# Three half-precision parts instead of two for the 32-wide tables in the dense graph-convolution products

A Trainium2 kernel in raw Bass, reviewed for correctness before it was run.

## The reference

~~~python
import numpy as np
import jax
import jax.numpy as jnp
def _softmax(x, axis=-1):
    return jax.nn.softmax(x, axis=axis)
def _gelu(x):
    return jax.nn.gelu(x, approximate=True)
def _silu(x):
    return jax.nn.silu(x)
def _sigmoid(x):
    return jax.nn.sigmoid(x)
def _layernorm(x, axis=-1, eps=1e-05):
    m = jnp.mean(x, axis=axis, keepdims=True)
    v = jnp.var(x, axis=axis, keepdims=True)
    return (x - m) / jnp.sqrt(v + eps)
def _scatter_add(tgt, idx, src, axis=0):
    return tgt.at[idx].add(src)
def _segment_sum(src, seg, n):
    return jax.ops.segment_sum(src, seg, n)
kernel_name = 'mk_gnn_resnorm_d4_gnn_r8_3fb17f'
def setup_inputs(seed: int=0):
    np.random.seed(seed)
    _w = jnp.asarray
    def _rec_inputs():
        import jax
        import jax.numpy as jnp
        _gk = jax.random.key(seed)
        x = -0.0005121 + 1.001 * jax.random.normal(jax.random.fold_in(_gk, 1), (6250, 64), jnp.float32)
        _s = jax.random.randint(jax.random.fold_in(_gk, 2), (100000,), 0, 6250, jnp.int32)
        _d = jax.random.randint(jax.random.fold_in(_gk, 3), (100000,), 0, 6250, jnp.int32)
        _loop = jnp.arange(6250, dtype=jnp.int32)
        src = jnp.concatenate([_s, _d, _loop])
        dst = jnp.concatenate([_d, _s, _loop])
        _o = jnp.argsort(dst, stable=True)
        src = src[_o]
        dst = dst[_o]
        edge_attr_64 = -6.74381e-05 + 0.999835 * jax.random.normal(jax.random.fold_in(_gk, 12), (206250, 64), jnp.float32)
        return (x, src, dst, edge_attr_64)
    x, src, dst, edge_attr_64 = _rec_inputs()
    def _L0_gnn_setup():
        import jax, jax.numpy as jnp
        import numpy as np
        N_NODES = 6250
        N_EDGES = 156250
        D_NODE = 64
        D_EDGE = 64
        M_OUT = 64
        U_OUT = 64
        key = jax.random.key(seed)
        k1, k2, k3, k4, k5, k6 = jax.random.split(key, 6)
        H = jax.random.normal(k1, (N_NODES, D_NODE), dtype=jnp.float32)
        Xe = jax.random.normal(k2, (N_EDGES, D_EDGE), dtype=jnp.float32)
        id_Xe = jax.random.randint(k3, (2, N_EDGES), 0, N_NODES, dtype=jnp.int64)
        M_W = jax.random.normal(k4, (M_OUT, D_NODE + D_EDGE), dtype=jnp.float32) * 0.05
        M_b = jnp.zeros((M_OUT,), dtype=jnp.float32)
        U_W = jax.random.normal(k5, (U_OUT, D_NODE + M_OUT), dtype=jnp.float32) * 0.05
        U_b = jnp.zeros((U_OUT,), dtype=jnp.float32)
        return {'H': H, 'Xe': Xe, 'id_Xe': id_Xe, 'M_W': M_W, 'M_b': M_b, 'U_W': U_W, 'U_b': U_b}
    _L0_gnn_all = _L0_gnn_setup()
    _L0_gnn_in = {k: v for k, v in _L0_gnn_all.items() if k in ('M_W', 'M_b', 'U_W', 'U_b')}
    del _L0_gnn_all
    def _L1_gnn_setup():
        import jax, jax.numpy as jnp
        import numpy as np
        N_NODES = 12500
        N_EDGES = 125000
        F_IN = 64
        F_HID = 32
        def gcn_conv(x, W, b, src, dst, n):
            h = x @ W
            ones = jnp.ones(src.shape[0], dtype=h.dtype)
            deg = jax.ops.segment_sum(ones, dst, num_segments=n) + 1.0
            dis = jax.lax.rsqrt(deg)
            norm = dis[src] * dis[dst]
            agg = jax.ops.segment_sum(h[src] * norm[:, None], dst, num_segments=n)
            agg = agg + h * (dis * dis)[:, None]
            return agg + b
        key = jax.random.key(seed)
        k = jax.random.split(key, 6)
        x = jax.random.normal(k[0], (N_NODES, F_IN), dtype=jnp.float32)
        edge_index = jax.random.randint(k[1], (2, N_EDGES), 0, N_NODES, dtype=jnp.int32)
        W1 = jax.random.normal(k[2], (F_IN, F_HID), dtype=jnp.float32) / np.sqrt(F_IN)
        b1 = jax.random.normal(k[3], (F_HID,), dtype=jnp.float32) * 0.01
        W2 = jax.random.normal(k[4], (F_HID, F_IN), dtype=jnp.float32) / np.sqrt(F_HID)
        b2 = jax.random.normal(k[5], (F_IN,), dtype=jnp.float32) * 0.01
        return {'x': x, 'edge_index': edge_index, 'W1': W1, 'b1': b1, 'W2': W2, 'b2': b2}
    _L1_gnn_all = _L1_gnn_setup()
    _L1_gnn_in = {k: v for k, v in _L1_gnn_all.items() if k in ('W1', 'b1', 'W2', 'b2')}
    del _L1_gnn_all
    def _L2_gnn_setup():
        import jax, jax.numpy as jnp
        import numpy as np
        N_NODES = 12500
        N_EDGES = 200000
        H, D = (4, 16)
        DE = 16
        DIN_N = 64
        DIN_E = 64
        key = jax.random.key(seed)
        ks = jax.random.split(key, 9)
        return {'inputs_node': jax.random.normal(ks[0], (N_NODES, DIN_N), dtype=jnp.float32), 'inputs_edge': jax.random.normal(ks[1], (N_EDGES, DIN_E), dtype=jnp.float32), 'src': jax.random.randint(ks[2], (N_EDGES,), 0, N_NODES, dtype=jnp.int32), 'dst': jax.random.randint(ks[3], (N_EDGES,), 0, N_NODES, dtype=jnp.int32), 'W_node': jax.random.normal(ks[4], (DIN_N, H * D), dtype=jnp.float32) * (1.0 / np.sqrt(DIN_N)), 'W_edge': jax.random.normal(ks[5], (DIN_E, H * DE), dtype=jnp.float32) * (1.0 / np.sqrt(DIN_E)), 'attn_query': jax.random.normal(ks[6], (H, D), dtype=jnp.float32) * (1.0 / np.sqrt(D)), 'attn_key': jax.random.normal(ks[7], (H, D), dtype=jnp.float32) * (1.0 / np.sqrt(D)), 'attn_edge': jax.random.normal(ks[8], (H, DE), dtype=jnp.float32) * (1.0 / np.sqrt(DE)), 'bias': jnp.zeros((H * D,), dtype=jnp.float32)}
    _L2_gnn_all = _L2_gnn_setup()
    _L2_gnn_in = {k: v for k, v in _L2_gnn_all.items() if k in ('W_node', 'W_edge', 'attn_query', 'attn_key', 'attn_edge', 'bias')}
    del _L2_gnn_all
    def _L3_gnn_setup():
        import jax, jax.numpy as jnp
        import numpy as np
        N = 12500
        E = 150000
        D = 64
        EPS = 1e-05
        def gcn_conv(x, src, dst, W, b):
            xw = x @ W
            deg = jnp.zeros((x.shape[0],), x.dtype).at[dst].add(1.0) + 1.0
            dinv = jax.lax.rsqrt(deg)
            norm = dinv[src] * dinv[dst]
            agg = jnp.zeros_like(xw).at[dst].add(norm[:, None] * xw[src])
            agg = agg + (dinv * dinv)[:, None] * xw
            return agg + b
        def batchnorm(x, gamma, beta):
            mu = x.mean(axis=0)
            var = x.var(axis=0)
            return gamma * (x - mu) * jax.lax.rsqrt(var + EPS) + beta
        key = jax.random.key(seed)
        ks = jax.random.split(key, 5)
        x = jax.random.normal(ks[0], (N, D), dtype=jnp.float32)
        edge_index = jax.random.randint(ks[1], (2, E), 0, N, dtype=jnp.int32)
        W1 = jax.random.normal(ks[2], (D, D), dtype=jnp.float32) * (1.0 / np.sqrt(D))
        W2 = jax.random.normal(ks[3], (D, D), dtype=jnp.float32) * (1.0 / np.sqrt(D))
        return {'x': x, 'edge_index': edge_index, 'W1': W1, 'b1': jnp.zeros((D,), jnp.float32), 'gamma1': jnp.ones((D,), jnp.float32), 'beta1': jnp.zeros((D,), jnp.float32), 'W2': W2, 'b2': jnp.zeros((D,), jnp.float32), 'gamma2': jnp.ones((D,), jnp.float32), 'beta2': jnp.zeros((D,), jnp.float32)}
    _L3_gnn_all = _L3_gnn_setup()
    _L3_gnn_in = {k: v for k, v in _L3_gnn_all.items() if k in ('W1', 'b1', 'gamma1', 'beta1', 'W2', 'b2', 'gamma2', 'beta2')}
    del _L3_gnn_all
    return {'x': x, 'src': src, 'dst': dst, 'edge_attr_64': edge_attr_64, 'L0_gnn_M_W': _L0_gnn_in['M_W'], 'L0_gnn_M_b': _L0_gnn_in['M_b'], 'L0_gnn_U_W': _L0_gnn_in['U_W'], 'L0_gnn_U_b': _L0_gnn_in['U_b'], 'L1_gnn_W1': _L1_gnn_in['W1'], 'L1_gnn_b1': _L1_gnn_in['b1'], 'L1_gnn_W2': _L1_gnn_in['W2'], 'L1_gnn_b2': _L1_gnn_in['b2'], 'L2_gnn_W_node': _L2_gnn_in['W_node'], 'L2_gnn_W_edge': _L2_gnn_in['W_edge'], 'L2_gnn_attn_query': _L2_gnn_in['attn_query'], 'L2_gnn_attn_key': _L2_gnn_in['attn_key'], 'L2_gnn_attn_edge': _L2_gnn_in['attn_edge'], 'L2_gnn_bias': _L2_gnn_in['bias'], 'L3_gnn_W1': _L3_gnn_in['W1'], 'L3_gnn_b1': _L3_gnn_in['b1'], 'L3_gnn_gamma1': _L3_gnn_in['gamma1'], 'L3_gnn_beta1': _L3_gnn_in['beta1'], 'L3_gnn_W2': _L3_gnn_in['W2'], 'L3_gnn_b2': _L3_gnn_in['b2'], 'L3_gnn_gamma2': _L3_gnn_in['gamma2'], 'L3_gnn_beta2': _L3_gnn_in['beta2']}
def reference(x, src, dst, edge_attr_64, L0_gnn_M_W, L0_gnn_M_b, L0_gnn_U_W, L0_gnn_U_b, L1_gnn_W1, L1_gnn_b1, L1_gnn_W2, L1_gnn_b2, L2_gnn_W_node, L2_gnn_W_edge, L2_gnn_attn_query, L2_gnn_attn_key, L2_gnn_attn_edge, L2_gnn_bias, L3_gnn_W1, L3_gnn_b1, L3_gnn_gamma1, L3_gnn_beta1, L3_gnn_W2, L3_gnn_b2, L3_gnn_gamma2, L3_gnn_beta2):
    import jax
    import jax.numpy as jnp
    def _L0_gnn_ref(H, Xe, id_Xe, M_W, M_b, U_W, U_b):
        import jax, jax.numpy as jnp
        import numpy as np
        N_NODES = 6250
        N_EDGES = 156250
        D_NODE = 64
        D_EDGE = 64
        M_OUT = 64
        U_OUT = 64
        features = H[id_Xe[0]]
        M_in = jnp.concatenate([features, Xe], axis=1)
        Y = jax.nn.relu(M_in @ M_W.T + M_b)
        Z = jax.ops.segment_sum(Y, id_Xe[1], num_segments=H.shape[0])
        U_in = jnp.concatenate([H, Z], axis=1)
        H_next = jax.nn.relu(U_in @ U_W.T + U_b)
        return H_next
    def _L1_gnn_ref(x, edge_index, W1, b1, W2, b2):
        import jax, jax.numpy as jnp
        import numpy as np
        N_NODES = 12500
        N_EDGES = 125000
        F_IN = 64
        F_HID = 32
        def gcn_conv(x, W, b, src, dst, n):
            h = x @ W
            ones = jnp.ones(src.shape[0], dtype=h.dtype)
            deg = jax.ops.segment_sum(ones, dst, num_segments=n) + 1.0
            dis = jax.lax.rsqrt(deg)
            norm = dis[src] * dis[dst]
            agg = jax.ops.segment_sum(h[src] * norm[:, None], dst, num_segments=n)
            agg = agg + h * (dis * dis)[:, None]
            return agg + b
        src, dst = (edge_index[0], edge_index[1])
        n = x.shape[0]
        h = jax.nn.relu(gcn_conv(x, W1, b1, src, dst, n))
        return gcn_conv(h, W2, b2, src, dst, n)
    def _L2_gnn_ref(inputs_node, inputs_edge, src, dst, W_node, W_edge, attn_query, attn_key, attn_edge, bias):
        import jax, jax.numpy as jnp
        import numpy as np
        N_NODES = 12500
        N_EDGES = 200000
        H, D = (4, 16)
        DE = 16
        DIN_N = 64
        DIN_E = 64
        n = inputs_node.shape[0]
        hn = (inputs_node @ W_node).reshape(n, H, D)
        he = (inputs_edge @ W_edge).reshape(-1, H, DE)
        w_q = jnp.einsum('nhd,hd->nh', hn, attn_query)
        w_k = jnp.einsum('nhd,hd->nh', hn, attn_key)
        w_e = jnp.einsum('ehd,hd->eh', he, attn_edge)
        logits = jax.nn.leaky_relu(w_k[src] + w_q[dst] + w_e, negative_slope=0.01)
        seg_max = jax.ops.segment_max(logits, dst, num_segments=n)
        seg_max = jnp.where(jnp.isfinite(seg_max), seg_max, 0.0)
        ex = jnp.exp(logits - seg_max[dst])
        denom = jax.ops.segment_sum(ex, dst, num_segments=n)
        attn = ex / denom[dst]
        msg = hn[src] * attn[:, :, None]
        out = jax.ops.segment_sum(msg, dst, num_segments=n)
        out = out.reshape(n, H * D) + bias
        out = out + inputs_node
        return out
    def _L3_gnn_ref(x, edge_index, W1, b1, gamma1, beta1, W2, b2, gamma2, beta2):
        import jax, jax.numpy as jnp
        import numpy as np
        N = 12500
        E = 150000
        D = 64
        EPS = 1e-05
        def gcn_conv(x, src, dst, W, b):
            xw = x @ W
            deg = jnp.zeros((x.shape[0],), x.dtype).at[dst].add(1.0) + 1.0
            dinv = jax.lax.rsqrt(deg)
            norm = dinv[src] * dinv[dst]
            agg = jnp.zeros_like(xw).at[dst].add(norm[:, None] * xw[src])
            agg = agg + (dinv * dinv)[:, None] * xw
            return agg + b
        def batchnorm(x, gamma, beta):
            mu = x.mean(axis=0)
            var = x.var(axis=0)
            return gamma * (x - mu) * jax.lax.rsqrt(var + EPS) + beta
        src, dst = (edge_index[0], edge_index[1])
        h = gcn_conv(x, src, dst, W1, b1)
        h = jax.nn.leaky_relu(batchnorm(h, gamma1, beta1), 0.01)
        h = gcn_conv(h, src, dst, W2, b2)
        h = jax.nn.leaky_relu(batchnorm(h, gamma2, beta2), 0.01)
        return h
    edge_index = jnp.stack([src, dst])
    x = _layernorm(x + _L0_gnn_ref(x, edge_attr_64, edge_index, L0_gnn_M_W, L0_gnn_M_b, L0_gnn_U_W, L0_gnn_U_b), axis=-1)
    x = _layernorm(x + _L1_gnn_ref(x, edge_index, L1_gnn_W1, L1_gnn_b1, L1_gnn_W2, L1_gnn_b2), axis=-1)
    x = _layernorm(x + _L2_gnn_ref(x, edge_attr_64, src, dst, L2_gnn_W_node, L2_gnn_W_edge, L2_gnn_attn_query, L2_gnn_attn_key, L2_gnn_attn_edge, L2_gnn_bias), axis=-1)
    x = _layernorm(x + _L3_gnn_ref(x, edge_index, L3_gnn_W1, L3_gnn_b1, L3_gnn_gamma1, L3_gnn_beta1, L3_gnn_W2, L3_gnn_b2, L3_gnn_gamma2, L3_gnn_beta2), axis=-1)
    return x
_drawn_inputs = setup_inputs
def setup_inputs(seed=0):
    import zlib
    import numpy as np
    out = dict(_drawn_inputs(seed))
    spreads = {'L0_gnn_M_b': (0.0, 0.1),
     'L0_gnn_U_b': (0.0, 0.268),
     'L2_gnn_bias': (0.0, 0.1),
     'L3_gnn_b1': (0.0, 0.8),
     'L3_gnn_gamma1': (1.0, 0.2),
     'L3_gnn_beta1': (0.0, 0.1),
     'L3_gnn_b2': (0.0, 0.8),
     'L3_gnn_gamma2': (1.0, 0.2),
     'L3_gnn_beta2': (0.0, 0.1)}
    factors = {'L1_gnn_b1': 8.0, 'L1_gnn_b2': 5.483}
    for name, (base, spread) in spreads.items():
        noise = np.random.default_rng([zlib.crc32(name.encode()), seed]).standard_normal(out[name].shape)
        drawn = base * np.exp(spread * noise) if base else spread * noise
        out[name] = jnp.asarray(drawn.astype(out[name].dtype))
    for name, factor in factors.items():
        out[name] = (out[name] * factor).astype(out[name].dtype)
    return out
~~~

## The kernel before

This version passed the check below.

Parts that the change does not touch are left out, as marked.

~~~python
import concourse.bass as bass
from concourse import mybir
from contextlib import ExitStack
F32 = mybir.dt.float32
BF16 = mybir.dt.bfloat16
F16 = mybir.dt.float16
F8 = mybir.dt.float8e4
I32 = mybir.dt.int32
ALU = mybir.AluOpType
ACT = mybir.ActivationFunctionType
AX = mybir.AxisListType.X
P = 125
D = 64
HEADS = 4
HD = D // HEADS
BIG = 1.0e30
GROUP = 3
BANK = 512
U = 22
BUFS = 3
PAIRS = U // 2
EPS = 1e-5
WIN = 5
STEP = 25
WIN_EDGES = 2 * P
WINS = P // WIN
PEAK = 16384.0
MAX_COUNT = 15
ABUFS = 5
HIST_CHUNKS = 21
FIRST_BLOCK = 24
FLAG_AT = 0.5
HC = 10
HSTEPS = 8
AW = HD + 1
ROW2 = HEADS * AW
def gnn_kernel(nc, a, out):
    N, E = a["x"].shape[0], a["src"].shape[0]
    B, J = N // P, E // P
    CHUNKS = J // U
    WGROUPS = N // (WIN * P)
    ITER = CHUNKS // BUFS
    ABLOCKS = CHUNKS - FIRST_BLOCK
# ... lines 44 to 46 left out
    with ctx:
        def sb(name, shape, dt=F32):
            return ctx.enter_context(nc.sbuf_tensor(name, shape, dt))
        sems = {}
        def S(name):
            if name not in sems:
                sems[name] = ctx.enter_context(nc.semaphore(name))
            return sems[name]
        def dram(name, shape):
            return nc.dram_tensor(name, shape, F32, kind="Internal").ap()
        adjacency = nc.dram_tensor("adjacency", [ABLOCKS, P, B * P // 2], BF16, kind="Internal").ap()
        SEGS = P // STEP
        WROWS = E // P * SEGS + 2 * SEGS
        FILLERS = (WROWS // SEGS + 1) * P - STEP - E
# ... lines 61 to 63 left out
        start_node = nc.dram_tensor("start_node", [N, 1], I32, kind="Internal").ap()
        tables = [dram(f"table{r}", [N, w]) for r, w in enumerate((D, 32, 32, ROW2, D, D))]
        sums = [dram(f"sums{r}", [E, w]) for r, w in enumerate((D, 32, 32, ROW2 + HEADS, D, D))]
        query_table = dram("query_table", [N, HEADS])
# ... lines 68 to 70 left out
        edge_logit = sb("edge_logit", [P, J, HEADS])
        big = sb("big", [P, J * HEADS])
        spare = sb("spare", [128, N])
        cross_sel = spare[0:P, :]
        X = sb("X", [P, B, D])
        Tflat = sb("Tflat", [P, B * (D + 2 * HEADS)])
        Zflat = sb("Zflat", [P, B * (ROW2 + HEADS)])
        tmpf = sb("tmpf", [P, B * (ROW2 + HEADS + 1)])
        idx = [sb(f"idx{k}", [P, U], I32) for k in range(BUFS)]
        gath_all = sb("gath_all", [P, BUFS * U * ROW2])
# ... lines 81 to 96 left out
        WG = sb("WG", [128, 128])
        WE = sb("WE", [128, 2 * (D + HEADS)])
        WU = sb("WU", [128, D])
        WN = sb("WN", [128, 2 * (D + 2 * HEADS)])
# ... lines 101 to 110 left out
        cum = sb("cum", [P, B])
        nt = sb("nt", [P, 4, D])
        endI = sb("endI", [P, B], I32)
        startnI = sb("startnI", [P, B], I32)
# ... lines 115 to 137 left out
        bnd = keys_all[:, 2 * HEADS * U:2 * HEADS * U + ROW2 + HEADS + 1]
        bmax = sb("bmax", [P, 3, HEADS])
        xe = [big[:, k * U * D:(k + 1) * U * D] for k in range(BUFS)]
        o = BUFS * U * D
        hotP, hotB = [], []
        for n in range(2):
            hotP.append(big[:, o:o + HC * P // 2].bitcast(BF16).rearrange("p (j n) -> p j n", j=HC))
            o += HC * P // 2
            hotB.append(big[:, o:o + HC * B // 2].bitcast(BF16).rearrange("p (j n) -> p j n", j=HC))
            o += HC * B // 2
        assert o <= J * HEADS and HC % 2 == 0 and HSTEPS % 2 == 0
        XZ = big[:, 0:B * 2 * D].rearrange("p (b f) -> p b f", b=B)
        query = big[:, :].rearrange("p (j h) -> p j h", h=HEADS)
        dstI = Zflat[:, 0:J].bitcast(I32)
        JH = HIST_CHUNKS * HSTEPS * HC
        dstF = Zflat[:, JH:JH + J]
        node_half = Zflat[:, 0:JH].bitcast(BF16)
        pnode, bnode = node_half[:, 0:JH], node_half[:, JH:2 * JH]
        RAW = 4 * P
        raw = [t[:, n * RAW:(n + 1) * RAW].rearrange("p (c j v) -> p c j v", c=2, j=P)
               for t, count in ((Tflat, 7), (tmpf, WGROUPS - 7)) for n in range(count)]
        raw_flat = [t[:, n * RAW:(n + 1) * RAW] for t, count in ((Tflat, 7), (tmpf, WGROUPS - 7)) for n in range(count)]
        keys = Zflat[:, 0:(ABLOCKS + 1) * WINS * 2].bitcast(BF16)
        edge_rec = Tflat[:, 0:2 * J].rearrange("p (j v) -> p j v", v=2)
        AB4 = B * P // 4 + 1
        ablock_space = [spare[0:P, n * AB4:(n + 1) * AB4] for n in range(BUFS)]
        ablock = [t.bitcast(F8)[:, 0:B * P].rearrange("p (b d) -> p b d", b=B) for t in ablock_space]
        junk = tmpf[:, 0:AB4].bitcast(F8)[:, 0:B * P].rearrange("p (b d) -> p b d", b=B)
        WK = WIN * B + P
        HOTS = 8
        winhot = [Tflat[:, n * WK:(n + 1) * WK].bitcast(BF16) for n in range(HOTS + 1)]
        assert BUFS * AB4 <= N and (HOTS + 1) * WK <= B * (D + 2 * HEADS) and WINS % HOTS == 1
        abuf_space = [values[:, 0:AB4], factor[:, 0:AB4], runs[:, 0:AB4], gath_all[:, 0:AB4], gath_all[:, AB4:2 * AB4]]
        abuf = [t.bitcast(F8)[:, 0:B * P].rearrange("p (b d) -> p b d", b=B) for t in abuf_space]
        def pairs_of_bytes(t):
            return t.bitcast(BF16)[:, 0:B * P // 2]
        def parts2(w):
            return big[:, 0:B * w].bitcast(F16).rearrange("p (b t f) -> p b t f", b=B, t=2)
        ps = ctx.enter_context(nc.psum_tensor("ps", [128, 8, BANK], F32))
        def v3(t, w, n=B):
            return t[:, 0:n * w].rearrange("p (b f) -> p b f", b=n)
        def chunk3(t, w):
            return t[:, 0:U * w].rearrange("p (j f) -> p j f", j=U)
        def run3(t, w):
            return t[:, 0:w * (U + 1)].rearrange("p (f j) -> p f j", f=w)
        def rowsof(r, i, k):
            v = sums[r].rearrange("(p j) f -> p j f", p=P)
            return v[:, bass.ds(i * (BUFS * U) + k * U, U), :]
        PASSW = (D, 32, 32, ROW2, D, D)
        GCN_NO = {1: 0, 2: 1, 4: 2, 5: 3}
        def seq(r):
            return GCN_NO[r] if r in GCN_NO else r // 3
        def PS(name, r):
            return S(name + "_gcn") if r in GCN_NO else S(name)
        CORRW = (D, 32, 32, ROW2 + HEADS + 1, D, D)
        def units(src, kind):
            if kind == "pair":
                return [src[:, 2 * u:2 * u + 2, :].rearrange("p b f -> p (b f)") for u in range(B // 2)]
            return [src[:, u, :] for u in range(B)]
        T64, T32, T72 = v3(Tflat, D), v3(Tflat, 32), v3(Tflat, D + 2 * HEADS)
        tmp64 = v3(tmpf, D)
        LINEARS = {
            "message": (units(X, "pair"), WG, 128),
            "update": (units(XZ, "one"), WU, D),
            "gcn11": (units(X, "pair"), W11, D),
            "gcn12": (units(tmp64, "pair"), W12, 128),
            "attend": (units(X, "pair"), WN, 2 * (D + 2 * HEADS)),
            "gcn31": (units(tmp64, "pair"), W31, 128),
            "gcn32": (units(tmp64, "pair"), W32, 128),
        }
        ORDER = list(LINEARS)
        group_base, g0 = {}, 0
        for name in ORDER:
            group_base[name] = g0
            g0 += -(-len(LINEARS[name][0]) // GROUP)
        def groups(name):
            us = LINEARS[name][0]
            return [us[i:i + GROUP] for i in range(0, len(us), GROUP)]
        BIASES = ("L0_gnn_M_b", "L0_gnn_U_b", "L1_gnn_b1", "L1_gnn_b2", "L2_gnn_bias", "L3_gnn_b1", "L3_gnn_gamma1",
                  "L3_gnn_beta1", "L3_gnn_b2", "L3_gnn_gamma2", "L3_gnn_beta2")
        W_LOADS = 18 + 4 + len(BIASES)
        HALVES = (range(0, 6), range(6, PAIRS))
        SIDE = ((range(0, 3), range(3, 6), range(6, HSTEPS)), (range(0, 8), range(8, 16), range(16, WINS)))
        PAIRS_W = (WINS + 1) // 2
        def pair_bank(p):
            return 7 if p == PAIRS_W - 1 else 4 + p % 3
        block = ctx.enter_context(nc.Block())
        @block.sync
        def _(sp):
# ... lines 227 to 265 left out
            def store_table(r, src):
                sp.wait_ge(PS("table_ready", r), seq(r) + 1)
                sp.dma_start(tables[r].rearrange("(b p) f -> p b f", p=P), src).then_inc(PS("table", r), 16)
            def gcn_loads(r, src):
                with sp.If(dense[0] == 1):
# ... lines 271 to 307 left out
            sp.wait_ge(S("table_ready"), 2)
            sp.dma_start(tables[3].rearrange("(b p) f -> p b f", p=P), T72[:, :, 0:ROW2]).then_inc(S("table"), 16)
            sp.dma_start(query_table.rearrange("(b p) f -> p b f", p=P), T72[:, :, ROW2:ROW2 + HEADS]).then_inc(S("query_table"), 16)
            sp.wait_ge(S("query_put"), 16 * B)
            sp.dma_start(big[:, :], query_start[0:E, :].rearrange("(p j) h -> p (j h)", p=P)).then_inc(S("query_back"), 16)
            gcn_loads(4, T64)
            gcn_loads(5, T64)
# ... lines 315 to 318 left out
        def _(g):
# ... lines 320 to 334 left out
            g.affine_select(out=shift4[:, :], in_=shift4[:, :], compare_op=ALU.not_equal, fill=1.0, base=1 - WIN,
                            pattern=[[-1, P]], channel_multiplier=1).then_inc(S("pool_const"), 1)
            def gather(dst, table, index, sem):
                g.indirect_dma_start(out=dst, out_offset=None, in_=table,
                                     in_offset=bass.IndirectOffsetOnAxis(ap=index, axis=0)).then_inc(sem, 16)
            def edge_pass(r):
                w = PASSW[r]
                r0 = seq(r) * CHUNKS
                g.wait_ge(PS("table", r), 16 * (seq(r) + 1))
                for lo, hi in ((0, FIRST_BLOCK // BUFS), (FIRST_BLOCK // BUFS, ITER)) if r == 0 else ((0, ITER),):
                    if lo:
                        gather_windows()
# ... lines 347 to 362 left out
            def node_gather(r):
# ... lines 364 to 367 left out
                for b in range(B):
                    gather(v3(Zflat, w)[:, b, :], sums[r], endI[:, b:b + 1], PS("nodes_gathered", r))
            for r in range(6):
                if r == 3:
# ... lines 372 to 378 left out
                if r in GCN_NO:
                    with g.If(dense == 0):
                        edge_pass(r)
                        node_gather(r)
                else:
                    edge_pass(r)
                    node_gather(r)
# ... lines 386 to 392 left out
        def _(pe):
            def linear(name):
# ... lines 395 to 397 left out
                def turn(n):
                    q = base + n
                    if q >= 2:
                        pe.wait_ge(S("lin_copied"), q - 1)
                    for i, u in enumerate(gs[n]):
                        last = pe.transpose(ps[:, q % 2, i * P:(i + 1) * P], u, ident[0:P, 0:P])
                    last.then_inc(S("lin_turned"), 1)
                turn(0)
                for n in range(len(gs)):
                    if n + 1 < len(gs):
                        turn(n + 1)
                    q = base + n
                    pe.wait_ge(S("lin_copied"), q + 1)
                    if q >= 2:
                        pe.wait_ge(S("lin_taken"), q - 1)
                    for i in range(len(gs[n])):
                        last = pe.matmul(ps[0:P, 2 + q % 2, i * ncol:(i + 1) * ncol], lin_in[q % 2][:, i, :], w[:, 0:ncol],
                                         start=True, stop=True)
                    last.then_inc(S("lin_done"), 1)
            def crossing(r, rhs):
                w = CORRW[r]
                per = min(8, BANK // w)
                pe.wait_ge(PS("cross_in", r), seq(r) + 1)
                for b in range(B):
                    last = pe.matmul(ps[0:P, b // per, (b % per) * w:(b % per + 1) * w], cross_sel[:, b * P:(b + 1) * P], rhs,
                                     start=True, stop=True)
                last.then_inc(PS("cross_out", r), 1)
            def gcn_products(r, rhs):
                w = PASSW[r]
                with pe.If(dense == 1):
                    pe.wait_ge(S("peak_in"), seq(r) + 1)
                    pe.matmul(ps[0:P, 7, 0:P], ones[:, :], tmpf[:, 0:P], start=True, stop=True).then_inc(S("peak_out"), 1)
                    pe.wait_ge(S("parts_ready"), seq(r) + 1)
                    with pe.Fori(0, B // ABUFS) as i:
                        for k in range(ABUFS):
                            pe.wait_ge(S(f"a{k}"), (i + (seq(r) * (B // ABUFS) + 1)) * 16)
                            pe.wait_ge(S("a_taken"), i * ABUFS + (seq(r) * B + k + 1))
                            pe.sem_inc(S("a_begun"), 1)
                            for b in range(B):
                                last = pe.matmul(ps[0:P, k, 0:2 * w], abuf[k][:, b, :],
                                                 parts2(w)[:, b, :, :].rearrange("p t f -> p (t f)"), start=(b == 0), stop=(b == B - 1))
                            last.then_inc(S("a_used"), 1)
                with pe.Else():
                    crossing(r, rhs)
            def column_sums(n):
                pe.wait_ge(S("colsum_in"), n + 1)
                pe.matmul(ps[0:P, 7, 0:D], ones[:, :], nt[:, 0, :], start=True, stop=True).then_inc(S("colsum_out"), 1)
            pe.wait_ge(S("loaded_w"), 16 * W_LOADS)
            pe.wait_ge(S("pool_const"), 12)
            pe.transpose(ps[:, 0, 0:128], srcG[:, :], ident[:, :])
            pe.transpose(ps[:, 1, 0:128], srcE[:, :], ident[:, :])
            pe.transpose(ps[:, 2, 0:D], srcU[:, :], ident[0:D, 0:D]).then_inc(S("w_turned"), 1)
            linear("message")
            pe.wait_ge(S("hist_zero"), 1)
            pe.matmul(ps[0:P, 7, 0:B], hotP[0][:, 0, :], hotB[0][:, 0, :], start=True, stop=False, skip_group_check=True).then_inc(S("hist_begun"), 1)
            pe.sem_inc(S("hot_used"), 2)
            pe.sem_inc(S("xt_turned"), 2 * BUFS)
            pe.sem_inc(S("a_used"), ABUFS)
            def turn_edges(i, k, h):
                q = (i * BUFS + k) * 2 + h
                if h == 0:
                    pe.wait_ge(S(f"xe{k % BUFS}"), (i + k // BUFS) * 16 + 16)
                pe.wait_ge(S("xt_copied"), q + 1)
                for u in HALVES[h]:
                    v = u - HALVES[h][0]
                    last = pe.transpose(ps[:, v // 4, (v % 4) * P:(v % 4 + 1) * P], xe[k % BUFS][:, u * 2 * D:(u + 1) * 2 * D], ident[0:P, 0:P])
                last.then_inc(S("xt_turned"), 1)
            def edge_products(i, k, h):
                q = (i * BUFS + k) * 2 + h
                pe.wait_ge(S("xt_copied"), q + 2)
                pe.wait_ge(S("edge_taken"), q + 1)
                for u in HALVES[h]:
                    v = u - HALVES[h][0]
                    last = pe.matmul(ps[0:P, 2 + v // 3, (v % 3) * 136:(v % 3 + 1) * 136], xT[:, u, :], WE[:, :], start=True, stop=True)
                last.then_inc(S("edge_done"), 1)
            def hist(i, k, parts):
                for part in parts:
                    pe.wait_ge(S("hot_ready"), (i * BUFS + k) * HSTEPS + (part + 1))
                    for j in range(HC):
                        last = pe.matmul(ps[0:P, 7, 0:B], hotP[part % 2][:, j, :], hotB[part % 2][:, j, :], start=False, stop=False, skip_group_check=True)
                    last.then_inc(S("hot_used"), 1)
            def windows(i, k, ws):
                for w in ws:
# ... lines 481 to 485 left out
                    bank = pair_bank(w // 2)
                    hb = winhot[HOTS if w == WINS - 1 else w % HOTS]
                    for c in range(2):
                        last = pe.matmul(ps[0:P, bank, WIN * B * (w % 2):WIN * B * (w % 2 + 1)],
                                         hb[:, 2 * WIN * B + c * P:2 * WIN * B + (c + 1) * P],
                                         hb[:, c * WIN * B:(c + 1) * WIN * B], start=(c == 0), stop=(c == 1))
                    last.then_inc(S("win_done"), 1)
            def no_side(i, k, part):
                pass
            def turn_windows():
                pe.wait_ge(S("windows_gathered"), 16 * 2 * WGROUPS)
                for n in range(WGROUPS):
                    if n >= 3:
                        pe.wait_ge(S("keys_taken"), n - 2)
                    for m in range(4):
                        last = pe.transpose(ps[0:P, 4 + n % 3, m * P:(m + 1) * P], raw[n][:, m // 2, :, m % 2], ident[0:P, 0:P])
                    last.then_inc(S("windows_turned"), 1)
            turn_edges(0, 0, 0)
            for lo, hi, side in ((0, HIST_CHUNKS // BUFS, hist), (HIST_CHUNKS // BUFS, FIRST_BLOCK // BUFS, no_side), (FIRST_BLOCK // BUFS, ITER, windows)):
# ... lines 505 to 534 left out
            for m in range(6):
                last = pe.matmul(ps[0:P, m // 4, (m % 4) * P:(m % 4 + 1) * P], ones[:, :], v3(tmpf, P, 6)[:, m, :],
                                 start=True, stop=True)
            last.then_inc(S("diag_out"), 1)
            crossing(3, bnd[:, :])
            gcn_products(4, chunk3(rows, D)[:, U - 1, :])
# ... lines 541 to 548 left out
        def _(act):
# ... lines 550 to 599 left out
            def copy_windows(i, k, pairs):
# ... lines 601 to 603 left out
                for p in pairs:
# ... lines 605 to 607 left out
                    act.copy(ablock[k][:, :, 2 * p * WIN:(2 * p + n) * WIN].rearrange("p b (w d) -> p w d b", w=n),
                             ps[0:P, pair_bank(p), 0:n * WIN * B].rearrange("p (w d b) -> p w d b", w=n, d=WIN),
                             saturate=False).then_inc(S("win_copied"), 1)
            def check_counts(i, k, part):
                pairs = WIN_PAIRS[part]
                lo, hi = pairs[0] * 2 * WIN, min((pairs[-1] + 1) * 2, WINS) * WIN
# ... lines 614 to 617 left out
            WIN_PAIRS = (range(0, 4), range(4, 8), range(8, PAIRS_W))
# ... lines 619 to 689 left out
        def _(dve):
# ... lines 691 to 697 left out
            TT, TS, STT, CP = dve.tensor_tensor, dve.tensor_scalar, dve.scalar_tensor_tensor, dve.tensor_copy
            def over(t, w):
                return t.unsqueeze(2).to_broadcast([P, t.shape[1], w])
            def row(t, n):
                return t.unsqueeze(1).to_broadcast([P, n, t.shape[1]])
            for t in (srcG, srcE, W11, W12, W31, W32, WE, WN):
                do(dve.memset(t[:, :], 0.0))
# ... lines 705 to 711 left out
            dve.wait_ge(S("loaded_idx"), 64)
            do(CP(srcI[:, J:J + BUFS * U], srcI[:, 0:BUFS * U]))
            do(CP(dstF, dstI))
            do(TT(keep[:, 1:J], dstF[:, 1:J], dstF[:, 0:J - 1], ALU.is_equal))
            q, rest, off = (spare[0:P, n * J:(n + 1) * J] for n in range(3))
            qI, srcF = tmpf[:, 0:J].bitcast(I32), tmpf[:, J:2 * J]
            def divide(t, quotient, remainder, by, q, qI, rest, off):
                do(TS(qI, t, 1.0 / by, -0.5 + 0.5 / by, ALU.mult, ALU.add))
                do(CP(q, qI))
                do(STT(rest, q, -float(by), t, ALU.mult, ALU.add))
                do(TS(off, rest, 0.0, None, ALU.is_lt))
                do(TT(q, q, off, ALU.subtract))
                do(STT(rest, off, float(by), rest, ALU.mult, ALU.add))
                do(TS(off, rest, float(by), None, ALU.is_ge))
                do(TT(quotient, q, off, ALU.add))
                do(STT(remainder, off, -float(by), rest, ALU.mult, ALU.add))
            do(CP(srcF, srcI[:, 0:J]))
            divide(srcF, srcF, edge_rec[:, :, 1], P, q, qI, rest, off)
            do(STT(edge_rec[:, :, 0], dstF, float(B), srcF, ALU.mult, ALU.add))
            do(dve.memset(keys_of[0][:, :, :], -1.0))
            tell("records_ready")
# ... lines 733 to 736 left out
            tell("zeros_ready")
            do(CP(edge_ends[:, 0:1], dstF[:, J - 1:J]))
            do(CP(edge_ends[:, 1:2], nextI[:, 0:1]))
            do(TT(edge_ends[:, 2:3], edge_ends[:, 0:1], edge_ends[:, 1:2], ALU.is_equal))
            dve.wait_ge(S("pool_const"), 12)
            dve.wait_ge(S("w_turned"), 1)
            do(CP(WG[:, :], ps[:, 0, 0:128]))
            for h in range(2):
                lo, hi = D * h, D * h + D
                do(CP(WE[lo:hi, 68 * h:68 * h + D], ps[lo:hi, 1, lo:hi]))
            do(CP(WU[:, :], ps[:, 2, 0:D]))
            for m, (w, t, at, step) in enumerate(((w_edge2, WE, D, 68), (w_node2, WN, D, 72), (w_node2, WN, D + HEADS, 72))):
                do(TT(wtmp[:, :], w[:, :], attn[:, m, :], ALU.mult))
                for h in range(2):
                    lo, hi = D * h, D * h + D
                    do(dve.tensor_reduce(t[lo:hi, step * h + at:step * h + at + HEADS],
                                         wtmp[lo:hi, :].rearrange("p (h d) -> p h d", h=HEADS), AX, ALU.add))
            dve.wait_ge(S("loaded_x"), 16)
            tell("in_message")
# ... lines 756 to 761 left out
            def product(name, op):
                ncol = LINEARS[name][2]
                per = 2 if len(LINEARS[name][0]) < B else 1
                for n, us in enumerate(groups(name)):
                    nb = len(us) * per
# ... lines 767 to 769 left out
            def rsqrt(t, w=B):
                do(CP(rs_in[:, 0:w], t))
                tell("root_in")
                roots[0] += 1
                dve.wait_ge(S("root_out"), roots[0])
                y, z = nt[:, 2, 0:w], nt[:, 3, 0:w]
                do(dve.reciprocal(y, rs_out[:, 0:w]))
                do(TT(z, y, y, ALU.mult))
# ... lines 778 to 781 left out
            def layer_norm():
                m, v = nt[:, 0, 0:B], nt[:, 1, 0:B]
                do(dve.tensor_reduce(m, X[:, :, :], AX, ALU.add))
                do(TS(m, m, 1.0 / D, None, ALU.mult))
                do(TT(X[:, :, :], X[:, :, :], over(m, D), ALU.subtract))
                do(TT(tmp64, X[:, :, :], X[:, :, :], ALU.mult))
                do(dve.tensor_reduce(v, tmp64, AX, ALU.add))
                do(TS(v, v, 1.0 / D, EPS, ALU.mult, ALU.add))
                rsqrt(v)
                do(TT(X[:, :, :], X[:, :, :], over(v, D), ALU.mult))
            def copy_keep(r, i, k):
                TS(keepc[:, :], keep[:, bass.ds(i * (BUFS * U) + k * U, U)], 1.0, None, ALU.mult).then_inc(PS("keepc_ready", r), 1)
            def first_indices():
                for k in range(BUFS):
                    CP(idx[k][:, :], srcI[:, k * U:(k + 1) * U]).then_inc(S("idx_ready"), 1)
                dve.wait_ge(S("idx_ready"), BUFS)
            def next_indices(r, i, k):
                TS(idx[k][:, :], srcI[:, bass.ds(i * (BUFS * U) + (BUFS + k) * U, U)], 1, None, ALU.mult).then_inc(PS("idx_ready", r), 1)
            def scan(r, c, w):
                gc = c + (seq(r) * CHUNKS + 1)
                dve.wait_ge(PS("factor_ready", r), gc)
                dve.wait_ge(PS("rows_ready", r), gc)
                dve.wait_ge(PS("carried", r), gc)
                dve.tensor_tensor_scan(runs[:, 0:w * (U + 1)], factor[:, 0:w * (U + 1)], values[:, 0:w * (U + 1)], 0.0,
                                       ALU.mult, ALU.add).then_inc(PS("scanned", r), 1)
                dve.wait_ge(PS("scanned", r), gc)
                CP(run3(values, w)[:, :, 0:1], run3(runs, w)[:, :, U:U + 1]).then_inc(PS("carried", r), 1)
            def finish_sums(r):
                w, n0 = PASSW[r], seq(r) + 1
                dve.wait_ge(PS("rows_ready", r), n0 * CHUNKS + 1)
                dve.wait_ge(PS("carried", r), n0 * CHUNKS + 1)
                tell(("cross_in_gcn" if r in GCN_NO else "cross_in"))
                dve.wait_ge(PS("nodes_gathered", r), 16 * B * n0)
                z = v3(Zflat, w)
                do(TT(z, z, over(mask[:, :], w), ALU.mult))
                dve.wait_ge(PS("cross_out", r), n0)
                for n in range(0, B, 8):
                    m = min(8, B - n)
                    do(TT(z[:, n:n + m, :], z[:, n:n + m, :], ps[0:P, n // 8, 0:m * w].rearrange("p (b f) -> p b f", b=m), ALU.add))
                return z
            def gcn_sums(r, table):
                w, z, n0 = PASSW[r], v3(Zflat, PASSW[r]), seq(r)
                tell("z_free_gcn")
                before = done[0]
                with dve.If(dense[0] == 1):
                    t2, peak, scale, back = parts2(w), nt[:, 0, 0:1], nt[:, 0, 1:2], nt[:, 0, 2:3]
                    do(dve.tensor_reduce(peak, table.rearrange("p b f -> p (b f)"), AX, ALU.max, apply_absolute_value=True))
                    do(TS(tmpf[:, 0:P], ident[0:P, 0:P], peak, None, ALU.mult))
                    tell("peak_in")
                    dve.wait_ge(S("peak_out"), n0 + 1)
                    do(dve.tensor_reduce(peak, ps[0:P, 7, 0:P], AX, ALU.max))
                    do(TS(back, peak, 1.0 / BIG, 1.0 / PEAK, ALU.max, ALU.mult))
                    do(dve.reciprocal(scale, back))
                    do(TS(t2[:, :, 0, :], table, scale, None, ALU.mult))
                    do(STT(t2[:, :, 1, :], table, scale, t2[:, :, 0, :], ALU.mult, ALU.subtract))
                    tell("parts_ready")
                    with dve.Fori(0, B // ABUFS) as i:
                        for k in range(ABUFS):
                            n = i * ABUFS + (n0 * B + k)
                            dve.wait_ge(S("a_used"), n + (ABUFS + 1))
                            dve.wait_ge(S("z_summed"), n + 1)
                            part = rows[:, k * D:k * D + w]
                            dve.tensor_reduce(part, ps[0:P, k, 0:2 * w].rearrange("p (t f) -> p f t", t=2), AX, ALU.add).then_inc(S("a_taken"), 1)
                            dve.wait_ge(S("a_taken"), n + (ABUFS + 1))
                            at = bass.ds(i * ABUFS + k, 1)
                            STT(z[:, at, :].rearrange("p a f -> p (a f)"), part, back, table[:, at, :].rearrange("p a f -> p (a f)"),
                                ALU.mult, ALU.add).then_inc(S("z_summed"), 1)
                    dve.wait_ge(S("z_summed"), (n0 + 1) * B + ABUFS)
                    dve.sem_inc(S("dve"), BRANCH - (done[0] - before))
                done[0] = before
                with dve.Else():
                    tell("table_ready_gcn")
                    do(dve.memset(values[:, :], 0.0))
                    do(dve.memset(factor[:, :], 0.0))
                    with dve.Fori(0, ITER) as i:
                        for k in range(BUFS):
                            c = i * BUFS + k
                            copy_keep(r, i, k)
                            dve.wait_ge(PS(f"gathered{k}", r), (i + (n0 * ITER + 1)) * (16 * U))
                            CP(run3(values, w)[:, :, 1:U + 1], chunk3(gath[k], w).rearrange("p j f -> p f j")).then_inc(PS("values_ready", r), 1)
                            dve.wait_ge(PS("values_ready", r), c + (n0 * CHUNKS + 1))
                            next_indices(r, i, k)
                            scan(r, c, w)
                    finish_sums(r)
                    do(TT(z, z, table, ALU.add))
                    dve.sem_inc(S("dve"), BRANCH - (done[0] - before))
                done[0] = before + BRANCH
                return z
            BRANCH = 32
            dense = [None]
            product("message", lambda v, b0, nb: TT(T64[:, b0:b0 + nb, :], v, row(bias[:, 0, :], nb), ALU.add))
            tell("table_ready")
            do(dve.memset(values[:, :], 0.0))
            do(dve.memset(checks[:, :], 0.0))
            do(dve.memset(check_bias, -float(MAX_COUNT)))
            tell("checked")
            tell("check_kept")
            tell("carried")
            tell("carried_gcn")
# ... lines 881 to 884 left out
            tell("idx_ready_gcn", BUFS)
            tell("a_taken", ABUFS)
            tell("z_summed", ABUFS)
            def take_edges(i, k, h):
# ... lines 889 to 898 left out
                for bank, at, n in banks:
                    v = ps[0:P, bank, 0:n * 68].rearrange("p (j f) -> p f j", j=n)
                    last = TT(run3(values, D)[:, :, 1 + at:1 + at + n], g3[:, at:at + n, :].rearrange("p j f -> p f j"), v[:, 0:D, :], ALU.add)
                last.then_inc(S("edge_taken"), 1)
            def hist(i, k, parts):
                for part in parts:
                    n = (i * BUFS + k) * HSTEPS + part
                    dve.wait_ge(S("hot_used"), n + 1)
                    at = bass.ds((i * BUFS + k) * (HSTEPS * HC) + part * HC, HC)
                    TT(hotP[part % 2], pnode[:, at].unsqueeze(2).to_broadcast([P, HC, P]),
                       iotaP[:, :].unsqueeze(1).to_broadcast([P, HC, P]), ALU.is_equal)
                    TT(hotB[part % 2], bnode[:, at].unsqueeze(2).to_broadcast([P, HC, B]),
                       iotaB[:, :].unsqueeze(1).to_broadcast([P, HC, B]), ALU.is_equal).then_inc(S("hot_ready"), 1)
            def take_keys():
                do(dve.memset(keys[:, N // WIN * 4:], -1.0))
                for n in range(WGROUPS):
                    dve.wait_ge(S("windows_turned"), n + 1)
                    turned = ps[0:P, 4 + n % 3, 0:4 * P].rearrange("p (c v w) -> p w c v", c=2, v=2)
                    k4 = keys[:, n * 4 * P:(n + 1) * 4 * P].rearrange("p (w c v) -> p w c v", c=2, v=2)
                    CP(k4[:, :, :, 1], turned[:, :, :, 1])
                    STT(k4[:, :, :, 0], turned[:, :, :, 0], -float(n * P * WIN * B), win_off[:, :].unsqueeze(2).to_broadcast([P, P, 2]),
                        ALU.add, ALU.subtract).then_inc(S("keys_taken"), 1)
                dve.wait_ge(S("keys_taken"), WGROUPS)
            def window_keys(i, k):
                n = i * BUFS - (FIRST_BLOCK - k)
                TS(keys_all[:, k % BUFS * (WINS * 4):(k % BUFS + 1) * (WINS * 4)], keys[:, bass.ds(n * (WINS * 4), WINS * 4)], 1.0, None, ALU.mult).then_inc(S("keys_ready"), 1)
            def windows(i, k, ws):
                for w in ws:
                    at = (i * BUFS - (FIRST_BLOCK - k)) * WINS + w
                    dve.wait_ge(S("win_done"), at + 1)
                    hb = winhot[HOTS if w == WINS - 1 else w % HOTS]
                    for c in range(2):
                        TS(hb[:, c * WIN * B:(c + 1) * WIN * B], iotaW[:, :], keys_of[k][:, w, 2 * c:2 * c + 1], None, ALU.is_equal)
                        last = TS(hb[:, 2 * WIN * B + c * P:2 * WIN * B + (c + 1) * P], iotaP[:, :], keys_of[k][:, w, 2 * c + 1:2 * c + 2], None, ALU.is_equal)
                    last.then_inc(S("winhot"), 1)
            def keep_checks(n, k):
                dve.wait_ge(S("checked"), n + 1)
                dve.wait_ge(S("check_kept"), n + 1)
                TT(check_max, check_max, check_parts[k], ALU.max).then_inc(S("check_kept"), 1)
            dve.wait_ge(S("hist_begun"), 1)
            def no_side(i, k, part):
                pass
            for lo, hi, side in ((0, HIST_CHUNKS // BUFS, hist), (HIST_CHUNKS // BUFS, FIRST_BLOCK // BUFS, no_side), (FIRST_BLOCK // BUFS, ITER, windows)):
# ... lines 942 to 966 left out
                dve.wait_ge(S("hot_used"), HIST_CHUNKS * HSTEPS + 2)
                do(CP(deg[:, :], ps[0:P, 7, 0:B]))
                tell("cum_in")
                dve.wait_ge(S("cum_out"), 1)
                tot, before_block, first = nt[:, 0, 0:B], nt[:, 1, 0:B], nt[:, 2, 0:B]
                do(CP(tot, ps[0:P, 7, 128:128 + B]))
                do(dve.tensor_tensor_scan(before_block, ones[:, 0:B], tot, 0.0, ALU.mult, ALU.add))
                do(TT(before_block, before_block, tot, ALU.subtract))
                do(TT(cum[:, :], ps[0:P, 7, 64:64 + B], before_block, ALU.add))
                tell("cum_in")
# ... lines 977 to 1047 left out
            with dve.Fori(0, ITER) as i:
                for k in range(BUFS):
# ... lines 1050 to 1065 left out
                    ldo(TT(expo[:, 0, :, :], expo[:, 0, :, :], mrun[:, :, 1:U + 1], ALU.subtract))
                    TT(expo[:, 1, :, :], logitT[:, :, :], mrun[:, :, 1:U + 1], ALU.subtract).then_inc(S("expo_in"), 1)
                    dve.wait_ge(S("expo_in"), c + 1)
                    dve.wait_ge(S("expo_out"), c + 1)
# ... lines 1070 to 1115 left out
            CW = CORRW[3]
# ... lines 1117 to 1175 left out
def kernel(**inputs):
# ... lines 1177 to 1181 left out
    for name, value in inputs.items():
        v = np.ascontiguousarray(value)
        arrays[name] = v
        args[name] = nc.dram_tensor(name, v.shape, mybir.dt.from_np(v.dtype), kind="ExternalInput").ap()
    out = nc.dram_tensor("out", inputs["x"].shape, F32, kind="ExternalOutput").ap()
# ... lines 1187 to 1190 left out
~~~

## The change

The dense path of the graph convolutions multiplies an 8-bit adjacency matrix by a node table that is scaled and split into fp16 parts, whose products are added again after PSUM. The 32-wide passes now split the table into three parts instead of two, so that the parts together carry the whole fp32 value, while the 64-wide passes keep two. `parts(w)` takes its part count from `PARTS`. The matmul width and the reduction over parts follow that count, and the second remainder is formed from an fp32 copy kept in `tmpf`.

~~~diff
--- before.py
+++ after.py
@@ -170,10 +170,12 @@
         abuf_space = [values[:, 0:AB4], factor[:, 0:AB4], runs[:, 0:AB4], gath_all[:, 0:AB4], gath_all[:, AB4:2 * AB4]]
         abuf = [t.bitcast(F8)[:, 0:B * P].rearrange("p (b d) -> p b d", b=B) for t in abuf_space]
         def pairs_of_bytes(t):
             return t.bitcast(BF16)[:, 0:B * P // 2]
-        def parts2(w):
-            return big[:, 0:B * w].bitcast(F16).rearrange("p (b t f) -> p b t f", b=B, t=2)
+        PARTS = {D: 2, 32: 3}
+        def parts(w):
+            n = PARTS[w]
+            return big[:, 0:B * n * w // 2].bitcast(F16).rearrange("p (b t f) -> p b t f", b=B, t=n)
         ps = ctx.enter_context(nc.psum_tensor("ps", [128, 8, BANK], F32))
         def v3(t, w, n=B):
             return t[:, 0:n * w].rearrange("p (b f) -> p b f", b=n)
         def chunk3(t, w):
@@ -433,10 +435,10 @@
                             pe.wait_ge(S(f"a{k}"), (i + (seq(r) * (B // ABUFS) + 1)) * 16)
                             pe.wait_ge(S("a_taken"), i * ABUFS + (seq(r) * B + k + 1))
                             pe.sem_inc(S("a_begun"), 1)
                             for b in range(B):
-                                last = pe.matmul(ps[0:P, k, 0:2 * w], abuf[k][:, b, :],
-                                                 parts2(w)[:, b, :, :].rearrange("p t f -> p (t f)"), start=(b == 0), stop=(b == B - 1))
+                                last = pe.matmul(ps[0:P, k, 0:PARTS[w] * w], abuf[k][:, b, :],
+                                                 parts(w)[:, b, :, :].rearrange("p t f -> p (t f)"), start=(b == 0), stop=(b == B - 1))
                             last.then_inc(S("a_used"), 1)
                 with pe.Else():
                     crossing(r, rhs)
             def column_sums(n):
@@ -823,26 +825,32 @@
                 w, z, n0 = PASSW[r], v3(Zflat, PASSW[r]), seq(r)
                 tell("z_free_gcn")
                 before = done[0]
                 with dve.If(dense[0] == 1):
-                    t2, peak, scale, back = parts2(w), nt[:, 0, 0:1], nt[:, 0, 1:2], nt[:, 0, 2:3]
+                    t2, peak, scale, back = parts(w), nt[:, 0, 0:1], nt[:, 0, 1:2], nt[:, 0, 2:3]
                     do(dve.tensor_reduce(peak, table.rearrange("p b f -> p (b f)"), AX, ALU.max, apply_absolute_value=True))
                     do(TS(tmpf[:, 0:P], ident[0:P, 0:P], peak, None, ALU.mult))
                     tell("peak_in")
                     dve.wait_ge(S("peak_out"), n0 + 1)
                     do(dve.tensor_reduce(peak, ps[0:P, 7, 0:P], AX, ALU.max))
                     do(TS(back, peak, 1.0 / BIG, 1.0 / PEAK, ALU.max, ALU.mult))
                     do(dve.reciprocal(scale, back))
                     do(TS(t2[:, :, 0, :], table, scale, None, ALU.mult))
-                    do(STT(t2[:, :, 1, :], table, scale, t2[:, :, 0, :], ALU.mult, ALU.subtract))
+                    if PARTS[w] == 2:
+                        do(STT(t2[:, :, 1, :], table, scale, t2[:, :, 0, :], ALU.mult, ALU.subtract))
+                    else:
+                        left = v3(tmpf, w)
+                        do(STT(left, table, scale, t2[:, :, 0, :], ALU.mult, ALU.subtract))
+                        do(CP(t2[:, :, 1, :], left))
+                        do(TT(t2[:, :, 2, :], left, t2[:, :, 1, :], ALU.subtract))
                     tell("parts_ready")
                     with dve.Fori(0, B // ABUFS) as i:
                         for k in range(ABUFS):
                             n = i * ABUFS + (n0 * B + k)
                             dve.wait_ge(S("a_used"), n + (ABUFS + 1))
                             dve.wait_ge(S("z_summed"), n + 1)
                             part = rows[:, k * D:k * D + w]
-                            dve.tensor_reduce(part, ps[0:P, k, 0:2 * w].rearrange("p (t f) -> p f t", t=2), AX, ALU.add).then_inc(S("a_taken"), 1)
+                            dve.tensor_reduce(part, ps[0:P, k, 0:PARTS[w] * w].rearrange("p (t f) -> p f t", t=PARTS[w]), AX, ALU.add).then_inc(S("a_taken"), 1)
                             dve.wait_ge(S("a_taken"), n + (ABUFS + 1))
                             at = bass.ds(i * ABUFS + k, 1)
                             STT(z[:, at, :].rearrange("p a f -> p (a f)"), part, back, table[:, at, :].rearrange("p a f -> p (a f)"),
                                 ALU.mult, ALU.add).then_inc(S("z_summed"), 1)
~~~

## The check

The check is the build for the chip, then a run in the instruction-level simulator with its race detector on. The run must end, and the outputs must be finite and agree with the reference within bounds. The ways it can end:

A. it passes
B. a data race: two accesses to the same memory (SBUF, PSUM or DRAM) that nothing orders, a PSUM bank conflict among them
C. a semaphore race: a wait that different increments can meet, or an increment or clear that is not ordered with a wait and can change what the wait sees
D. deadlock or hang: instructions wait on each other for ever, whether the build finds the cycle, the simulator stops, or the run times out
E. NaN or inf turns up in an output or on the way
F. wrong values: finite, but they differ from the reference by more than the check allows
G. a read of memory that was never written or still holds another tile's data, or an access out of bounds
H. the build refuses the kernel: no space, an operand or instruction that the hardware rules do not allow, or a check of the builder such as low-precision accumulation
I. the chip stops the program with an error

## The review, before the run

Sizes: N=6250, P=125, B=50, J=1650, ABUFS=5. Passes 1 and 2 have w=32; passes 4 and 5 have w=64.

**Layout of `parts(w)`.**
- For w=64 the slice is `big[:, 0:50*2*64//2]`, which is 3200 words as before.
- For w=32 it is 50\*3\*32//2 = 2400 words, or 4800 fp16 values, and 4800/(50\*3) = 32. The rearrangement is exact and fits the 6600 columns of `big`.

**New columns 1600:2400 of `big`.**
- Earlier users are `xe`, the hot buffers and `XZ`, all in pass 0 or the update product. DVE consumes `lin_done` of "update" before pass 1.
- The query load into `big` waits for `query_put`, which follows the pass-3 table.
- Between passes 1 and 2, DVE has waited on `a_used` for every block, so PE no longer reads the old parts.

**`left = v3(tmpf, w)`, the place that deserves the least trust.** It takes `tmpf[:, 0:1600]`, where only columns 0:125 were touched at this point before.
- PE reads `tmpf[:, 0:P]` for the peak. `dve.wait_ge(S("peak_out"), n0 + 1)` stands before the write of `left`.
- `raw` and `junk` alias `tmpf` in pass 0. The layer norm writes `tmp64` (3200 columns) afterwards, so those accesses must already be ordered.
- "gcn12" reads `tmp64` after pass 2, once its aggregate has been put there. Any leftover of `left` in unused columns is finite, at most about 4, and should meet zero rows of `W12`.
- A value kept in `tmpf` across `gcn_sums` in unshown lines would be lost. Nothing shown does that: the table is in `Tflat`, the sums in `Zflat`, the residual in `X`.

**Ordering on DVE.** The remainder, copy and second remainder each go through `do`, the completion-counting wrapper. The read of `t2[:, :, 1, :]` therefore follows its write. `parts_ready` is told after the last of them, and PE waits for it before any product.

**Counts.** The dense branch now has 9 `do` calls for w=32 and 7 for w=64. `dve.sem_inc(S("dve"), BRANCH - (done[0] - before))` adds 23 or 25, so both branches end at 32. The `a_used`, `a_taken` and `z_summed` counts per block are unchanged.

**PSUM.** The output is `ps[0:P, k, 0:96]`: 96 of 512 fp32 columns, one bank per k, with `start=(b == 0)`. DVE reads the same 96 columns after `a_used`, and PE reuses the bank only after `a_taken`. No wider region is read. The Trainium skill's PSUM page limits a matmul output to one bank, and this is well inside.

**Operands.**
- The moving slice `p t f -> p (t f)` is 96 contiguous fp16 values.
- The reduction view `p f t` with t=3 is [125, 32, 3], giving fp32 [125, 32].
- `left` and each part have shape [125, 50, 32]. Both inputs of the new subtract start at partition 0.
- fp32 to fp16 output, and an fp16 input beside an fp32 one, were already used by the old remainder line.

**Numerics.**
- The table is scaled to a peak of 16384, below the fp16 maximum.
- The first part's error is at most 4, since the ulp is 8 in the top binade. The second part's error is at most about 2^-10, and the third holds what remains.
- The split is closer to the fp32 table than two parts were. No path makes inf or NaN.

**Names.** The name `parts` is also a parameter of both `hist` functions, where it is local. A plain local called `parts` in an unshown part of the PE or DVE body would shadow the function and break the build. None is visible. `parts2` has no visible user left.

Chances: A 92%, B 2%, C 0.5%, D 0.5%, E 0.5%, F 2%, G 0.5%, H 1.5%, I 0.5%.
Forecast: A.

## The result

The version passed the check.

## Which parts matter

Each of these was run through the same check:

- the change without its part at lines 844 to 844 (from `dve.tensor_reduce(part, ps[0:P, k, 0:2 * w].rearrange("p (t f) -> p f `) of the kernel before: passed the check

## Why

The change enlarges two buffers in use, adds two instructions on DVE and widens one PSUM output. Each has an order that was already in the code, or one that the code recomputes.

**The part buffer.** For w=32, `parts(w)` covers `big[:, 0:2400]` instead of `big[:, 0:1600]`. The earlier owners printed are the `xe` slices (1408 columns each, so `xe[1]` covers 1408:2816) and `XZ` (columns 0:6400). Both already overlapped the old range, so the new columns bring in no new owner among those printed. The hot buffers start at 3\*22\*64 = 4224, outside the new range.

**Rewriting the parts in the next pass.** `dve.wait_ge(S("a_used"), n + (ABUFS + 1))` reaches 55 at the last block of pass 1 (n = 49). PE gives 5 credits at first and one per block, so 55 means that all 50 blocks are finished and PE no longer reads the parts. Writing new parts before that would race with PE.

**The scratch `left`.** It takes `tmpf[:, 0:1600]` of 3650 columns. PE reads the first 125 as the moving operand of the peak product. DVE waits on `peak_out` at `dve.wait_ge(S("peak_out"), n0 + 1)` before it writes `left`. Moving the split above that wait would open a race.

**Handing over.** All three steps of the split are inside `do(...)`, and `tell("parts_ready")` comes after them. Telling earlier would let PE read parts that are half written.

**The shared count.** The dense branch now has 9 `do` calls for w=32 and 7 for w=64. `dve.sem_inc(S("dve"), BRANCH - (done[0] - before))` takes the difference from the counter, so both branches still end 32 higher. A constant there would have been wrong for one of the widths.

**PSUM.** The output has 3\*32 = 96 fp32 columns of a 512-column bank. Within the block loop, PE reuses each of banks 0 to 4 only after `a_taken`. The sequence of counts did not change.

**Numerics.** After scaling, the peak is about 2^14. The first fp16 part leaves a remainder of up to about 4. The second leaves up to about 2^-10, which is about 2^-24 of the peak. The third part carries only that.

**The run with a part left out.** With the reduction left at `0:2 * w` and `t=2`, the version also passed. Columns 0:64 then hold the first two parts, and the third is computed and multiplied but never read. So the pass does not depend on the third part being added. This agrees with its size, and with the kernel before, which passed with two parts.

What is not settled: no run shows that the third part is right or improves the result, because the check does not notice its absence. Nor is it shown that the simulated run took the dense branch, since `dense` is set in lines left out. If it did not, both passes say little about the values here. The slips named above were not run.

## On a chip

The third part is often very small after scaling and may be subnormal in fp16; how the chip's TensorE treats such operands is not stated on any page or in any run shown. The PSUM page of the Trainium skill says that two engines on one bank and quadrant at once raise an error on the chip; the `a_used` and `a_taken` waits in the code are what keep PE and DVE apart on banks 0 to 4 in the block loop, and no run on a chip is shown.

## The review in hindsight

The forecast was right. The deciding steps were the wait on `peak_out` before `left` overwrites PE's operand, and the count that `BRANCH - (done[0] - before)` evens out for both widths.

There are two small flaws. The review lists the hot buffers among the earlier users of columns 1600:2400, but they begin at 3\*22\*64 = 4224; the conclusion is unaffected. It also worked out that the second part leaves "at most about 2^-10" and that the peak is 16384, but did not divide the two. The quotient, about 2^-24, would have suggested that the check could hardly tell three parts from two, and so that a pass says little about whether the third part is right. The run with the old reduction agrees with that.

## What to carry to other kernels

When a value is split into one more part, compute the size of that part relative to the peak and compare it with what the check can see; here the version passed even when the extra part was never added. A pass then shows at most that the new buffers and counts did no harm on the path that the run took, and shows nothing about the extra precision. When scratch or operand space grows, list the earlier owners of exactly the new columns, and find what orders the last access, read or write, by any engine (the writing one included) or a DMA before the first new write.
